# A change to a kernel

A Trainium2 kernel in Tile for eight cores. Each change is traced through the code before it is run; then its result is given, and at the end why.

## The reference

~~~python
import numpy as np
import jax
import jax.numpy as jnp
def _softmax(x, axis=-1):
    return jax.nn.softmax(x, axis=axis)
def _gelu(x):
    return jax.nn.gelu(x, approximate=True)
def _silu(x):
    return jax.nn.silu(x)
def _sigmoid(x):
    return jax.nn.sigmoid(x)
def _layernorm(x, axis=-1, eps=1e-05):
    m = jnp.mean(x, axis=axis, keepdims=True)
    v = jnp.var(x, axis=axis, keepdims=True)
    return (x - m) / jnp.sqrt(v + eps)
def _scatter_add(tgt, idx, src, axis=0):
    return tgt.at[idx].add(src)
def _segment_sum(src, seg, n):
    return jax.ops.segment_sum(src, seg, n)
kernel_name = 'mk_conv_preact_d1_conv_nchw256_r2_d849b3'
def setup_float32(seed: int=0):
    np.random.seed(seed)
    _w = jnp.asarray
    def _rec_inputs():
        import jax
        import jax.numpy as jnp
        _gk = jax.random.key(0)
        x = -0.0002091 + 1 * jax.random.normal(jax.random.fold_in(_gk, 1), (32, 128, 56, 56), jnp.float32)
        return x
    x = _rec_inputs()
    def _L0_conv_setup():
        import jax, jax.numpy as jnp
        import numpy as np
        THRESHOLD = 0.05
        def _quantize(weight, Wp, Wn):
            max_val = jnp.max(jnp.abs(weight))
            safe_max = jnp.where(max_val > 0, max_val, jnp.ones_like(max_val))
            w_norm = jnp.where(max_val > 0, weight / safe_max, weight)
            delta = THRESHOLD * jnp.max(jnp.abs(w_norm))
            tern = jnp.where(w_norm > delta, 1.0, jnp.where(w_norm < -delta, -1.0, 0.0)).astype(weight.dtype)
            wq = jnp.where(tern > 0, Wp[0] * tern, jnp.where(tern < 0, Wn[0] * tern, tern))
            return wq
        key = jax.random.key(0)
        k1, k2, k3 = jax.random.split(key, 3)
        x = jax.random.normal(k1, (32, 128, 56, 56), dtype=jnp.float32)
        weight = jax.random.normal(k2, (128, 128, 3, 3), dtype=jnp.float32) * 0.05
        bias = jax.random.normal(k3, (128,), dtype=jnp.float32) * 0.01
        Wp = jnp.ones((1,), dtype=jnp.float32)
        Wn = jnp.ones((1,), dtype=jnp.float32)
        return {'x': x, 'weight': weight, 'bias': bias, 'Wp': Wp, 'Wn': Wn}
    _L0_conv_all = _L0_conv_setup()
    _L0_conv_in = {k: v for k, v in _L0_conv_all.items() if k in ('weight', 'bias', 'Wp', 'Wn')}
    del _L0_conv_all
    return {'x': x, 'L0_conv_weight': _L0_conv_in['weight'], 'L0_conv_bias': _L0_conv_in['bias'], 'L0_conv_Wp': _L0_conv_in['Wp'], 'L0_conv_Wn': _L0_conv_in['Wn']}
def reference_float32(x, L0_conv_weight, L0_conv_bias, L0_conv_Wp, L0_conv_Wn):
    import jax
    import jax.numpy as jnp
    def _L0_conv_ref(x, weight, bias, Wp, Wn):
        import jax, jax.numpy as jnp
        import numpy as np
        THRESHOLD = 0.05
        def _quantize(weight, Wp, Wn):
            max_val = jnp.max(jnp.abs(weight))
            safe_max = jnp.where(max_val > 0, max_val, jnp.ones_like(max_val))
            w_norm = jnp.where(max_val > 0, weight / safe_max, weight)
            delta = THRESHOLD * jnp.max(jnp.abs(w_norm))
            tern = jnp.where(w_norm > delta, 1.0, jnp.where(w_norm < -delta, -1.0, 0.0)).astype(weight.dtype)
            wq = jnp.where(tern > 0, Wp[0] * tern, jnp.where(tern < 0, Wn[0] * tern, tern))
            return wq
        wq = _quantize(weight, Wp, Wn)
        out = jax.lax.conv_general_dilated(x, wq, window_strides=(1, 1), padding=((1, 1), (1, 1)), lhs_dilation=(1, 1), rhs_dilation=(1, 1), dimension_numbers=('NCHW', 'OIHW', 'NCHW'), feature_group_count=1)
        return out + bias[None, :, None, None]
    def _gn(v, G=32, eps=1e-05):
        B_, C_, H_, W_ = v.shape
        g = v.reshape(B_, G, C_ // G, H_, W_)
        m = jnp.mean(g, axis=(2, 3, 4), keepdims=True)
        s = jnp.var(g, axis=(2, 3, 4), keepdims=True)
        return ((g - m) / jnp.sqrt(s + eps)).reshape(v.shape)
    def _ln_c(v, eps=1e-06):
        m = jnp.mean(v, axis=1, keepdims=True)
        s = jnp.var(v, axis=1, keepdims=True)
        return (v - m) / jnp.sqrt(s + eps)
    def _ln_t(v, eps=1e-05):
        m = jnp.mean(v, axis=-1, keepdims=True)
        s = jnp.var(v, axis=-1, keepdims=True)
        return (v - m) / jnp.sqrt(s + eps)
    def _to_tokens(v):
        B_, C_, H_, W_ = v.shape
        return v.reshape(B_, C_, H_ * W_).transpose(0, 2, 1)
    def _from_tokens(t, like):
        B_, C_, H_, W_ = like.shape
        return t.transpose(0, 2, 1).reshape(B_, C_, H_, W_)
    x = x + _L0_conv_ref(_gn(x), L0_conv_weight, L0_conv_bias, L0_conv_Wp, L0_conv_Wn)
    return x
_drawn_inputs = setup_float32
def setup_float32(seed=0):
    import zlib
    import numpy as np
    out = dict(_drawn_inputs(seed))
    spreads = {}
    factors = {'L0_conv_bias': 174.019}
    for name, (base, spread) in spreads.items():
        noise = np.random.default_rng([zlib.crc32(name.encode()), seed]).standard_normal(out[name].shape)
        drawn = base * np.exp(spread * noise) if base else spread * noise
        out[name] = jnp.asarray(drawn.astype(out[name].dtype))
    for name, factor in factors.items():
        out[name] = (out[name] * factor).astype(out[name].dtype)
    return out
def setup_inputs():
    return {k: jnp.asarray(v).astype(jnp.bfloat16) for k, v in setup_float32(0).items()}
def reference(**inputs):
    out = reference_float32(**{k: v.astype(jnp.float32) for k, v in inputs.items()})
    return jax.tree.map(lambda v: v.astype(jnp.bfloat16), out)
~~~

## The kernel

This version passes the check below.

~~~python
import math
import numpy as np
import concourse.bass as bass
from concourse import mybir
from concourse.masks import make_identity
from concourse.libnrt import ArmIdentity, get_fabric
BF = mybir.dt.bfloat16
F32 = mybir.dt.float32
ACT = mybir.ActivationFunctionType
ALU = mybir.AluOpType
AX = mybir.AxisListType
ET = mybir.EngineType
N_CORES = 8
NS = 4
H = 56
HW = H * H
CH = 8 * H
NCH = HW // CH
PW = H + 2
EPS = 1e-5
THR = float(np.float32(0.05))
ACT_CHUNKS = (0, 4)
DVE_CHUNKS = tuple(c for c in range(NCH) if c not in ACT_CHUNKS)
UNITS = [[(0, 4), (4, 4)] + [(8 * i, 8) for i in range(1, 7)]] + [[(8 * i, 8) for i in range(7)]] * 3
ROUNDS = [(0, r, n) for r, n in UNITS[0]]
ROUNDS += [(1, 0, 16), (1, 16, 16), (1, 32, 24)]
ROUNDS += [(2, 0, 24), (2, 24, 32), (3, 0, 24), (3, 24, 32)]
SLOT = [0, 1, 2, 0]
DUMMY_A, DUMMY_B, DUMMY_C = 8, 8, 8
def input_shard_spec():
    return {"x": (("core_a", "core_b", "hbm"), None, None, None)}
_BY_LOGICAL = {}
def _chip(arm):
    if not _BY_LOGICAL:
        for k in range(128):
            a = ArmIdentity(k, n=128)
            _BY_LOGICAL[a.logical] = a.pa
    base = arm.logical - arm.logical % N_CORES
    return [_BY_LOGICAL[base + r] for r in range(N_CORES)]
def kernel(tc, ins, outs):
    nc = tc.nc
    x, w, bias = ins["x"], ins["L0_conv_weight"], ins["L0_conv_bias"]
    wp, wn = ins["L0_conv_Wp"], ins["L0_conv_Wn"]
    xv = x.rearrange("n c h w -> n c (h w)")
    ov = outs[0].rearrange("(r n) c h w -> n c r (h w)", n=NS)
    fabric = get_fabric()
    with tc.sbuf_pool(name="const", bufs=1) as cp, \
         tc.sbuf_pool(name="work", bufs=2) as wk, \
         tc.psum_pool(name="ps", bufs=5) as pp, \
         tc.psum_pool(name="ps1", bufs=1) as pt:
        xr = cp.tile([128, NS, HW], BF, name="xr")
        recv = cp.tile([128, 3, 7, HW], BF, name="recv")
        wraw = cp.tile([128, 128 * 9], BF, name="wraw")
        wq = cp.tile([128, 9, 128], BF, name="wq")
        wT = cp.tile([128, 9, 128], BF, name="wT")
        wb = cp.tile([128, 9, 128], BF, name="wb")
        wa = cp.tile([128, 9, 128], BF, name="wa")
        ident = cp.tile([128, 128], BF, name="ident")
        gm = cp.tile([128, 128], F32, name="gm")
        gm0 = cp.tile([128, 128], F32, name="gm0")
        biasb = cp.tile([128, 1], BF, name="biasb")
        wpn = cp.tile([128, 2], BF, name="wpn")
        wpnf = cp.tile([128, 2], F32, name="wpnf")
        biasf = cp.tile([128, 1], F32, name="biasf")
        epst = cp.tile([128, 1], F32, name="epst")
        thr2 = cp.tile([128, 2], F32, name="thr2")
        ones1 = cp.tile([1, 128], BF, name="ones1")
        junk = cp.tile([128, CH], BF, name="junk")
        mx = cp.tile([128, 1], BF, name="mx")
        m1 = cp.tile([1, 1], BF, name="m1")
        dpn = cp.tile([128, 2], F32, name="dpn")
        asum = cp.tile([128, len(ACT_CHUNKS), 2], F32, name="asum")
        xns = [cp.tile([128, PW * PW], BF, name=f"xn{i}") for i in range(2)]
        tp = pt.tile([128, 9, 128], BF, name="tp")
        sm = pt.tile([128, 512], F32, name="sm")
        def stats_chunk(st, j, i, c):
            nc.vector.bn_stats(out=st[:, i, :], in_=xr[:, j, c * CH:(c + 1) * CH])
        def stats_act(i):
            c = ACT_CHUNKS[i]
            xc = xr[:, 0, c * CH:(c + 1) * CH]
            nc.scalar.activation(out=junk[:], in_=xc, func=ACT.Identity, scale=1.0 / HW,
                                 accum_out=asum[:, i, 0:1])
            nc.scalar.activation(out=junk[:], in_=xc, func=ACT.Square, scale=1.0 / math.sqrt(HW),
                                 accum_out=asum[:, i, 1:2])
        def moments(j, st, n):
            mv = wk.tile([128, 2], F32, name="mv")
            nc.vector.bn_aggr(out=mv[:], in_=st[:, :n, :].rearrange("p a b -> p (a b)"))
            nc.vector.scalar_tensor_tensor(out=mv[:, 1:2], in0=mv[:, 0:1], scalar=mv[:, 0:1], in1=mv[:, 1:2],
                                           op0=ALU.mult, op1=ALU.add)
            return mv
        def coefs(gp):
            gs = wk.tile([128, 2], F32, name="gs")
            nc.vector.tensor_copy(gs[:], gp)
            ng = wk.tile([128, 4], F32, name="ng")
            nc.vector.scalar_tensor_tensor(out=ng[:, 0:1], in0=gs[:, 0:1], scalar=gs[:, 0:1], in1=gs[:, 1:2],
                                           op0=ALU.mult, op1=ALU.subtract)
            nc.scalar.activation(out=ng[:, 1:2], in_=ng[:, 0:1], func=ACT.Sqrt, bias=epst[:], scale=-1.0)
            nc.vector.reciprocal(out=ng[:, 2:3], in_=ng[:, 1:2])
            return gs, ng
        def nbias(gs, ng):
            nc.vector.scalar_tensor_tensor(out=ng[:, 3:4], in0=gs[:, 0:1], scalar=-1.0, in1=ng[:, 2:3],
                                           op0=ALU.mult, op1=ALU.mult)
        def xview(j):
            return xr[:, j, :].rearrange("p (h w) -> p h w", w=H)
        def pad(j):
            return xns[j % 2][:].rearrange("p (h w) -> p h w", w=PW)
        def norm_act(j, ng, a, b):
            nc.scalar.activation(out=pad(j)[:, 1 + a:1 + b, 1:57], in_=xview(j)[:, a:b, :], func=ACT.Identity,
                                 bias=ng[:, 3:4], scale=ng[:, 2:3])
        def conv(j, r, n):
            ps = pp.tile([128, 8, H], F32, name="cps")
            for k in range(9):
                kh, kw = divmod(k, 3)
                nc.tensor.matmul(ps[:, :n, :], lhsT=wq[:, k, :], rhs=pad(j)[:, r + kh:r + kh + n, kw:kw + H],
                                 start=(k == 0), stop=(k == 8))
            return ps
        def evac(j, r, n, ps):
            xc = xr[:, j, r * H:(r + n) * H]
            nc.vector.scalar_tensor_tensor(out=xc, in0=ps[:, :n, :].rearrange("p a b -> p (a b)"),
                                           scalar=biasf[:], in1=xc, op0=ALU.add, op1=ALU.add)
        def dummy(n):
            for _ in range(n):
                nc.tensor.matmul(sm[:, 256:384], lhsT=ident[:], rhs=ident[:], start=True, stop=True)
        with tc.manual_schedule(engines={ET.PE, ET.DVE, ET.Activation, ET.SP}):
            def ld(eng, a, b):
                eng.dma_start(out=xr[:, 0, a * CH:b * CH], in_=xv[0, :, a * CH:b * CH])
            nc.sync.dma_start(out=wraw[:], in_=w.rearrange("o i a b -> o (i a b)"))
            ld(nc.scalar, 0, 1)
            ld(nc.sync, 1, 3)
            ld(nc.scalar, 3, 5)
            ld(nc.sync, 5, 7)
            with nc.allow_non_contiguous_dma(reason="tiny parameter vectors"):
                nc.sync.dma_start(out=wpn[:, 0:1], in_=wp.rearrange("(c o) -> c o", o=1).to_broadcast([128, 1]))
                nc.sync.dma_start(out=wpn[:, 1:2], in_=wn.rearrange("(c o) -> c o", o=1).to_broadcast([128, 1]))
                nc.sync.dma_start(out=biasb[:], in_=bias.rearrange("(c o) -> c o", o=1))
            for j in range(1, NS):
                nc.sync.dma_start(out=xr[:, j, :], in_=xv[j, :, :])
            make_identity(nc, ident[:])
            nc.vector.memset(epst[:], EPS)
            nc.vector.memset(gm[:], 0.25)
            gv = gm[:].rearrange("p (g u) -> p g u", u=4)
            nc.gpsimd.affine_select(out=gv, in_=gv, pattern=[[-4, 32], [0, 4]], compare_op=ALU.is_ge,
                                    fill=0.0, base=0, channel_multiplier=1)
            nc.gpsimd.affine_select(out=gv, in_=gv, pattern=[[4, 32], [0, 4]], compare_op=ALU.is_ge,
                                    fill=0.0, base=3, channel_multiplier=-1)
            nc.scalar.activation(out=dpn[:, 0:1], in_=epst[:], func=ACT.Sqrt)
            nc.vector.memset(thr2[:, 0:1], THR)
            nc.vector.memset(thr2[:, 1:2], -THR)
            nc.vector.memset(ones1[:], 1.0)
            for t in xns:
                nc.vector.memset(t[:, 0:PW + 1], 0.0)
                nc.vector.memset(t[:, PW * PW - PW - 1:PW * PW], 0.0)
                edge = t[:, 2 * PW - 1:2 * PW - 1 + 56 * PW].rearrange("p (h w) -> p h w", w=PW)
                nc.vector.memset(edge[:, :, 0:2], 0.0)
            nc.vector.tensor_scalar(out=gm0[:], in0=gm[:], scalar1=len(DVE_CHUNKS) / NCH, scalar2=None, op0=ALU.mult)
            wv = wraw[:].rearrange("o (i k) -> o i k", k=9)
            for k in range(9):
                nc.tensor.transpose(tp[:, k, :], wv[:, :, k], ident[:])
            nc.vector.tensor_reduce(out=mx[:], in_=wraw[:], axis=AX.X, op=ALU.max, apply_absolute_value=True)
            st = wk.tile([128, NCH, 6], F32, name="st")
            stats_chunk(st, 0, 0, DVE_CHUNKS[0])
            stats_chunk(st, 0, 1, DVE_CHUNKS[1])
            stats_chunk(st, 0, 2, DVE_CHUNKS[2])
            stats_act(0)
            nc.scalar.copy(wT[:], tp[:])
            stats_chunk(st, 0, 3, DVE_CHUNKS[3])
            dummy(DUMMY_A)
            nc.tensor.matmul(sm[0:1, 0:128], lhsT=mx[:], rhs=ident[:], start=True, stop=True)
            dummy(DUMMY_B)
            nc.vector.reduce_max(out=m1[:], in_=sm[0:1, 0:128], axis=AX.X)
            nc.tensor.matmul(sm[:, 128:129], lhsT=ones1[:], rhs=m1[:], start=True, stop=True)
            dummy(DUMMY_C)
            stats_act(1)
            nc.scalar.copy(wpnf[:], wpn[:])
            nc.scalar.copy(biasf[:], biasb[:])
            for i in range(4, len(DVE_CHUNKS)):
                stats_chunk(st, 0, i, DVE_CHUNKS[i])
            nc.vector.tensor_tensor(out=dpn[:], in0=sm[:, 128:129].to_broadcast([128, 2]), in1=thr2[:], op=ALU.mult)
            mv = moments(0, st, len(DVE_CHUNKS))
            gp = sm[:, 130:132]
            for i in range(len(ACT_CHUNKS)):
                nc.tensor.matmul(gp, lhsT=gm[:], rhs=asum[:, i, :], start=(i == 0), stop=False)
            nc.tensor.matmul(gp, lhsT=gm0[:], rhs=mv[:], start=False, stop=True)
            def quant(a, b):
                nc.vector.tensor_scalar(out=wb[:, a:b, :], in0=wT[:, a:b, :], scalar1=dpn[:, 1:2],
                                        scalar2=wpnf[:, 1:2], op0=ALU.is_lt, op1=ALU.mult)
                nc.vector.tensor_scalar(out=wa[:, a:b, :], in0=wT[:, a:b, :], scalar1=dpn[:, 0:1],
                                        scalar2=wpnf[:, 0:1], op0=ALU.is_gt, op1=ALU.mult)
                nc.vector.tensor_tensor(out=wq[:, a:b, :], in0=wa[:, a:b, :], in1=wb[:, a:b, :], op=ALU.subtract)
            quant(0, 3)
            gs, ng = coefs(gp)
            nc.vector.tensor_scalar(out=pad(0)[:, 1:7, 1:57], in0=xview(0)[:, 0:6, :], scalar1=gs[:, 0:1],
                                    scalar2=ng[:, 2:3], op0=ALU.subtract, op1=ALU.mult)
            nbias(gs, ng)
            quant(3, 9)
            for a, b in [(6, 17), (17, 33), (33, 49), (49, 56)]:
                norm_act(0, ng, a, b)
            for j in range(NS):
                units = UNITS[j]
                todo = list(range(NCH))
                for u, (r, n) in enumerate(units):
                    ps = conv(j, r, n)
                    evac(j, r, n, ps)
                    if j + 1 == NS:
                        continue
                    if u == 0:
                        st = wk.tile([128, NCH, 6], F32, name="st")
                    if u >= len(units) - 7:
                        for c in todo[:2]:
                            stats_chunk(st, j + 1, c, c)
                        todo = todo[2:]
                    if u == len(units) - 4:
                        mv = moments(j + 1, st, NCH)
                    if u == len(units) - 3:
                        gp = sm[:, 132 + 2 * j:134 + 2 * j]
                        nc.tensor.matmul(gp, lhsT=gm[:], rhs=mv[:], start=True, stop=True)
                        gs, ng = coefs(gp)
                        nbias(gs, ng)
                        norm_act(j + 1, ng, 0, 28)
                        norm_act(j + 1, ng, 28, 56)
        groups = [list(range(N_CORES))]
        pid = nc.sync.partition_id()
        half = [(1, 4), (4, 8)]
        def px(r, n):
            return slice(r * H, (r + n) * H)
        for part in range(2):
            rounds = [t for t in ROUNDS if t[0] // 2 == part]
            used = sorted({SLOT[j] for j, _, _ in rounds})
            with tc.collective(replica_groups=groups, sems=2 * len(rounds), alternate_barrier_sems=True,
                               shared_outs=[recv[:, s, :, :] for s in used]) as cc:
                cc.wait_entry_barrier(synchronizes=[])
                for arm in tc.SwitchCoreId([ET.Pool], n=128):
                    rk = arm.logical % N_CORES
                    peers = _chip(arm)
                    root = peers[0]
                    masks = [fabric.get_dma_mask(p.rid, int(p.se_id), root.rid, int(root.se_id)) for p in peers]
                    for k, (j, r, n) in enumerate(rounds):
                        if rk == 0:
                            for h, (lo, hi) in enumerate(half):
                                inc = sum(m.bit_count() for m in masks[lo:hi])
                                cc.wait_inc(cc.sems[2 * k + h], inc,
                                            acquire=[recv[:, SLOT[j], lo - 1:hi - 1, px(r, n)]])
                        else:
                            h = 0 if rk < half[0][1] else 1
                            cc.remote_dma(recv[:, SLOT[j], rk - 1, px(r, n)], xr[:, j, px(r, n)],
                                          remote_sem=cc.sems[2 * k + h], pid=root.pnc, routing_id=root.rid,
                                          dma_engine_mask=masks[rk])
            with tc.manual_schedule(engines={ET.SP}):
                with tc.If(pid == 0):
                    for j, r, n in rounds:
                        nc.sync.dma_start(out=ov[j, :, 0, px(r, n)], in_=xr[:, j, px(r, n)])
                        for lo, hi in half:
                            nc.sync.dma_start(out=ov[j, :, lo:hi, px(r, n)],
                                              in_=recv[:, SLOT[j], lo - 1:hi - 1, px(r, n)])
~~~

## The check

Each version is built for the chip and then run in the instruction-level simulator with its race detector on. The run must end, and the outputs must be finite and agree with the reference within bounds. A version can fail by a data race, a semaphore race, a deadlock, NaN or inf, wrong values, a read of memory that it has not written, or a refusal by the build. The simulator fills memory that was never written with NaN and refuses most reads of bytes that still belong to an earlier tile. Tile gives a tile its slot at its first write; tiles of one tag take their slots in the order in which the code first writes them, while other ready work may be reordered; a deadlock over slots is found when the kernel is built.

## Change 1, to the kernel above

~~~diff
--- before.py
+++ after.py
@@ -19,14 +19,15 @@
 PW = H + 2
 EPS = 1e-5
 THR = float(np.float32(0.05))
-ACT_CHUNKS = (0, 4)
-DVE_CHUNKS = tuple(c for c in range(NCH) if c not in ACT_CHUNKS)
-UNITS = [[(0, 4), (4, 4)] + [(8 * i, 8) for i in range(1, 7)]] + [[(8 * i, 8) for i in range(7)]] * 3
+N_ACT = 5
+N_DVE = NCH - N_ACT
+UNITS = [[(0, 5), (5, 5), (10, 6)] + [(8 * i, 8) for i in range(2, 7)]] + [[(8 * i, 8) for i in range(7)]] * 3
 ROUNDS = [(0, r, n) for r, n in UNITS[0]]
-ROUNDS += [(1, 0, 16), (1, 16, 16), (1, 32, 24)]
-ROUNDS += [(2, 0, 24), (2, 24, 32), (3, 0, 24), (3, 24, 32)]
+ROUNDS += [(j, r, n) for j in (1, 2) for r, n in ((0, 16), (16, 16), (32, 16), (48, 8))]
+ROUNDS += [(3, r, n) for r, n in ((0, 16), (16, 16), (32, 24))]
 SLOT = [0, 1, 2, 0]
-DUMMY_A, DUMMY_B, DUMMY_C = 8, 8, 8
+PART = [0, 0, 0, 1]
+DUMMY_A, DUMMY_B, DUMMY_C = 2, 12, 12
 def input_shard_spec():
     return {"x": (("core_a", "core_b", "hbm"), None, None, None)}
 _BY_LOGICAL = {}
@@ -58,43 +59,51 @@
         ident = cp.tile([128, 128], BF, name="ident")
         gm = cp.tile([128, 128], F32, name="gm")
         gm0 = cp.tile([128, 128], F32, name="gm0")
+        gmb = cp.tile([128, 128], BF, name="gmb")
+        gsel = cp.tile([128, 32], F32, name="gsel")
+        diag = cp.tile([128, 128], BF, name="diag")
+        onesb = cp.tile([128, 128], BF, name="onesb")
         biasb = cp.tile([128, 1], BF, name="biasb")
         wpn = cp.tile([128, 2], BF, name="wpn")
         wpnf = cp.tile([128, 2], F32, name="wpnf")
         biasf = cp.tile([128, 1], F32, name="biasf")
         epst = cp.tile([128, 1], F32, name="epst")
         thr2 = cp.tile([128, 2], F32, name="thr2")
-        ones1 = cp.tile([1, 128], BF, name="ones1")
-        junk = cp.tile([128, CH], BF, name="junk")
-        mx = cp.tile([128, 1], BF, name="mx")
-        m1 = cp.tile([1, 1], BF, name="m1")
+        junk = cp.tile([128, 2 * CH], BF, name="junk")
+        mx = cp.tile([128, 1], F32, name="mx")
+        mall = cp.tile([128, 1], F32, name="mall")
         dpn = cp.tile([128, 2], F32, name="dpn")
-        asum = cp.tile([128, len(ACT_CHUNKS), 2], F32, name="asum")
+        asum = cp.tile([128, 2, 4], F32, name="asum")
         xns = [cp.tile([128, PW * PW], BF, name=f"xn{i}") for i in range(2)]
         tp = pt.tile([128, 9, 128], BF, name="tp")
         sm = pt.tile([128, 512], F32, name="sm")
+        warm = pp.tile([128, 8, H], F32, name="cps")[:].rearrange("p a b -> p (a b)")[:, 0:128]
+        xs = pp.tile([128, 8, H], F32, name="cps")[:, 0:2, :].rearrange("p a b -> p (a b)")
         def stats_chunk(st, j, i, c):
             nc.vector.bn_stats(out=st[:, i, :], in_=xr[:, j, c * CH:(c + 1) * CH])
-        def stats_act(i):
-            c = ACT_CHUNKS[i]
-            xc = xr[:, 0, c * CH:(c + 1) * CH]
-            nc.scalar.activation(out=junk[:], in_=xc, func=ACT.Identity, scale=1.0 / HW,
-                                 accum_out=asum[:, i, 0:1])
-            nc.scalar.activation(out=junk[:], in_=xc, func=ACT.Square, scale=1.0 / math.sqrt(HW),
-                                 accum_out=asum[:, i, 1:2])
-        def moments(j, st, n):
-            mv = wk.tile([128, 2], F32, name="mv")
-            nc.vector.bn_aggr(out=mv[:], in_=st[:, :n, :].rearrange("p a b -> p (a b)"))
+        def square_act(a, b, col):
+            nc.scalar.activation(out=junk[:, :(b - a) * CH], in_=xr[:, 0, a * CH:b * CH], func=ACT.Square,
+                                 scale=1.0 / math.sqrt(HW), accum_out=asum[:, 1, col:col + 1])
+        def sum_pe(c):
+            q = CH // 4
+            for i in range(4 * c, 4 * c + 4):
+                nc.tensor.matmul(xs, lhsT=gmb[:], rhs=xr[:, 0, i * q:(i + 1) * q], start=(i == 0),
+                                 stop=(i == 4 * N_ACT - 1))
+        def moments(mv, st, n):
+            nc.vector.bn_aggr(out=mv, in_=st[:, :n, :].rearrange("p a b -> p (a b)"))
             nc.vector.scalar_tensor_tensor(out=mv[:, 1:2], in0=mv[:, 0:1], scalar=mv[:, 0:1], in1=mv[:, 1:2],
                                            op0=ALU.mult, op1=ALU.add)
-            return mv
-        def coefs(gp):
+        def coefs(gp, parts, meanwhile=lambda: None):
             gs = wk.tile([128, 2], F32, name="gs")
-            nc.vector.tensor_copy(gs[:], gp)
+            if parts > 1:
+                nc.vector.tensor_reduce(out=gs[:], in_=gp.rearrange("p (a b) -> p a b", b=parts), axis=AX.X, op=ALU.add)
+            else:
+                nc.vector.tensor_copy(gs[:], gp)
             ng = wk.tile([128, 4], F32, name="ng")
             nc.vector.scalar_tensor_tensor(out=ng[:, 0:1], in0=gs[:, 0:1], scalar=gs[:, 0:1], in1=gs[:, 1:2],
                                            op0=ALU.mult, op1=ALU.subtract)
             nc.scalar.activation(out=ng[:, 1:2], in_=ng[:, 0:1], func=ACT.Sqrt, bias=epst[:], scale=-1.0)
+            meanwhile()
             nc.vector.reciprocal(out=ng[:, 2:3], in_=ng[:, 1:2])
             return gs, ng
         def nbias(gs, ng):
@@ -120,79 +129,95 @@
                                            scalar=biasf[:], in1=xc, op0=ALU.add, op1=ALU.add)
         def dummy(n):
             for _ in range(n):
-                nc.tensor.matmul(sm[:, 256:384], lhsT=ident[:], rhs=ident[:], start=True, stop=True)
-        with tc.manual_schedule(engines={ET.PE, ET.DVE, ET.Activation, ET.SP}):
+                nc.tensor.matmul(warm, lhsT=ident[:], rhs=ident[:], start=True, stop=True)
+        with tc.manual_schedule(engines={ET.PE, ET.DVE, ET.Activation, ET.SP, ET.Pool}):
             def ld(eng, a, b):
                 eng.dma_start(out=xr[:, 0, a * CH:b * CH], in_=xv[0, :, a * CH:b * CH])
+            def col(v):
+                return v.rearrange("(c o) -> c o", o=1)
             nc.sync.dma_start(out=wraw[:], in_=w.rearrange("o i a b -> o (i a b)"))
             ld(nc.scalar, 0, 1)
             ld(nc.sync, 1, 3)
             ld(nc.scalar, 3, 5)
-            ld(nc.sync, 5, 7)
             with nc.allow_non_contiguous_dma(reason="tiny parameter vectors"):
-                nc.sync.dma_start(out=wpn[:, 0:1], in_=wp.rearrange("(c o) -> c o", o=1).to_broadcast([128, 1]))
-                nc.sync.dma_start(out=wpn[:, 1:2], in_=wn.rearrange("(c o) -> c o", o=1).to_broadcast([128, 1]))
-                nc.sync.dma_start(out=biasb[:], in_=bias.rearrange("(c o) -> c o", o=1))
+                ld(nc.sync, 5, 6)
+                ld(nc.sync, 6, 7)
+                nc.sync.dma_start(out=wpn[:, 0:1], in_=col(wp).to_broadcast([128, 1]))
+                nc.sync.dma_start(out=wpn[:, 1:2], in_=col(wn).to_broadcast([128, 1]))
+                nc.sync.dma_start(out=biasb[:], in_=col(bias))
             for j in range(1, NS):
                 nc.sync.dma_start(out=xr[:, j, :], in_=xv[j, :, :])
+            nc.vector.memset(epst[:], EPS)
+            nc.vector.memset(gsel[:], 0.25)
             make_identity(nc, ident[:])
-            nc.vector.memset(epst[:], EPS)
-            nc.vector.memset(gm[:], 0.25)
-            gv = gm[:].rearrange("p (g u) -> p g u", u=4)
-            nc.gpsimd.affine_select(out=gv, in_=gv, pattern=[[-4, 32], [0, 4]], compare_op=ALU.is_ge,
+            nc.gpsimd.affine_select(out=gsel[:], in_=gsel[:], pattern=[[-4, 32]], compare_op=ALU.is_ge,
                                     fill=0.0, base=0, channel_multiplier=1)
-            nc.gpsimd.affine_select(out=gv, in_=gv, pattern=[[4, 32], [0, 4]], compare_op=ALU.is_ge,
+            nc.gpsimd.affine_select(out=gsel[:], in_=gsel[:], pattern=[[4, 32]], compare_op=ALU.is_ge,
                                     fill=0.0, base=3, channel_multiplier=-1)
+            gs4 = gsel[:].rearrange("p (g u) -> p g u", u=1).to_broadcast([128, 32, 4])
+            nc.gpsimd.tensor_copy(out=gm[:].rearrange("p (g u) -> p g u", u=4), in_=gs4)
+            nc.gpsimd.tensor_scalar(out=gm0[:], in0=gm[:], scalar1=N_DVE / NCH, scalar2=0.0, op0=ALU.mult, op1=ALU.add)
             nc.scalar.activation(out=dpn[:, 0:1], in_=epst[:], func=ACT.Sqrt)
             nc.vector.memset(thr2[:, 0:1], THR)
             nc.vector.memset(thr2[:, 1:2], -THR)
-            nc.vector.memset(ones1[:], 1.0)
+            nc.vector.memset(onesb[:], 1.0)
+            nc.vector.memset(asum[:], 0.0)
             for t in xns:
                 nc.vector.memset(t[:, 0:PW + 1], 0.0)
                 nc.vector.memset(t[:, PW * PW - PW - 1:PW * PW], 0.0)
                 edge = t[:, 2 * PW - 1:2 * PW - 1 + 56 * PW].rearrange("p (h w) -> p h w", w=PW)
                 nc.vector.memset(edge[:, :, 0:2], 0.0)
-            nc.vector.tensor_scalar(out=gm0[:], in0=gm[:], scalar1=len(DVE_CHUNKS) / NCH, scalar2=None, op0=ALU.mult)
             wv = wraw[:].rearrange("o (i k) -> o i k", k=9)
             for k in range(9):
                 nc.tensor.transpose(tp[:, k, :], wv[:, :, k], ident[:])
             nc.vector.tensor_reduce(out=mx[:], in_=wraw[:], axis=AX.X, op=ALU.max, apply_absolute_value=True)
+            nc.vector.tensor_scalar(out=diag[:], in0=ident[:], scalar1=mx[:], scalar2=None, op0=ALU.mult)
+            nc.scalar.copy(gmb[:].rearrange("p (g u) -> p g u", u=4), gs4)
+            square_act(0, 1, 1)
+            square_act(1, 3, 2)
+            square_act(3, 5, 3)
+            sum_pe(0)
+            nc.tensor.matmul(sm[:, 0:128], lhsT=onesb[:], rhs=diag[:], start=True, stop=True)
+            sum_pe(1)
+            sum_pe(2)
+            sum_pe(3)
+            sum_pe(4)
+            dummy(DUMMY_B)
+            nc.scalar.activation(out=junk[:, :CH // 4], in_=xs, func=ACT.Identity, scale=1.0 / HW,
+                                 accum_out=asum[:, 0, 1:2])
+            for a in range(0, 9, 3):
+                nc.scalar.copy(wT[:, a:a + 3, :], tp[:, a:a + 3, :])
+            nc.gpsimd.tensor_copy(out=wpnf[:], in_=wpn[:])
+            nc.scalar.copy(biasf[:], biasb[:])
             st = wk.tile([128, NCH, 6], F32, name="st")
-            stats_chunk(st, 0, 0, DVE_CHUNKS[0])
-            stats_chunk(st, 0, 1, DVE_CHUNKS[1])
-            stats_chunk(st, 0, 2, DVE_CHUNKS[2])
-            stats_act(0)
-            nc.scalar.copy(wT[:], tp[:])
-            stats_chunk(st, 0, 3, DVE_CHUNKS[3])
-            dummy(DUMMY_A)
-            nc.tensor.matmul(sm[0:1, 0:128], lhsT=mx[:], rhs=ident[:], start=True, stop=True)
-            dummy(DUMMY_B)
-            nc.vector.reduce_max(out=m1[:], in_=sm[0:1, 0:128], axis=AX.X)
-            nc.tensor.matmul(sm[:, 128:129], lhsT=ones1[:], rhs=m1[:], start=True, stop=True)
+            nc.vector.reduce_max(out=mall[:], in_=sm[:, 0:128], axis=AX.X)
+            stats_chunk(st, 0, 0, N_ACT)
+            nc.vector.tensor_tensor(out=dpn[:], in0=mall[:].to_broadcast([128, 2]), in1=thr2[:], op=ALU.mult)
+            stats_chunk(st, 0, 1, N_ACT + 1)
+            moments(asum[:, :, 0], st, N_DVE)
+            gp = sm[:, 128:136]
+            gp4 = gp.rearrange("p (a b) -> p a b", b=4)
+            nc.tensor.matmul(gp4[:, :, 1:4], lhsT=gm[:], rhs=asum[:, :, 1:4], start=True, stop=True)
+            nc.tensor.matmul(gp4[:, :, 0], lhsT=gm0[:], rhs=asum[:, :, 0], start=True, stop=True)
             dummy(DUMMY_C)
-            stats_act(1)
-            nc.scalar.copy(wpnf[:], wpn[:])
-            nc.scalar.copy(biasf[:], biasb[:])
-            for i in range(4, len(DVE_CHUNKS)):
-                stats_chunk(st, 0, i, DVE_CHUNKS[i])
-            nc.vector.tensor_tensor(out=dpn[:], in0=sm[:, 128:129].to_broadcast([128, 2]), in1=thr2[:], op=ALU.mult)
-            mv = moments(0, st, len(DVE_CHUNKS))
-            gp = sm[:, 130:132]
-            for i in range(len(ACT_CHUNKS)):
-                nc.tensor.matmul(gp, lhsT=gm[:], rhs=asum[:, i, :], start=(i == 0), stop=False)
-            nc.tensor.matmul(gp, lhsT=gm0[:], rhs=mv[:], start=False, stop=True)
-            def quant(a, b):
+            def below(a, b):
                 nc.vector.tensor_scalar(out=wb[:, a:b, :], in0=wT[:, a:b, :], scalar1=dpn[:, 1:2],
                                         scalar2=wpnf[:, 1:2], op0=ALU.is_lt, op1=ALU.mult)
+            def above(a, b):
                 nc.vector.tensor_scalar(out=wa[:, a:b, :], in0=wT[:, a:b, :], scalar1=dpn[:, 0:1],
                                         scalar2=wpnf[:, 0:1], op0=ALU.is_gt, op1=ALU.mult)
+            def ternary(a, b):
                 nc.vector.tensor_tensor(out=wq[:, a:b, :], in0=wa[:, a:b, :], in1=wb[:, a:b, :], op=ALU.subtract)
-            quant(0, 3)
-            gs, ng = coefs(gp)
+            below(0, 3)
+            above(0, 3)
+            ternary(0, 3)
+            gs, ng = coefs(gp, 4, lambda: below(3, 9))
             nc.vector.tensor_scalar(out=pad(0)[:, 1:7, 1:57], in0=xview(0)[:, 0:6, :], scalar1=gs[:, 0:1],
                                     scalar2=ng[:, 2:3], op0=ALU.subtract, op1=ALU.mult)
             nbias(gs, ng)
-            quant(3, 9)
+            above(3, 9)
+            ternary(3, 6)
+            ternary(6, 9)
             for a, b in [(6, 17), (17, 33), (33, 49), (49, 56)]:
                 norm_act(0, ng, a, b)
             for j in range(NS):
@@ -210,11 +235,12 @@
                             stats_chunk(st, j + 1, c, c)
                         todo = todo[2:]
                     if u == len(units) - 4:
-                        mv = moments(j + 1, st, NCH)
+                        mv = wk.tile([128, 2], F32, name="mv")
+                        moments(mv[:], st, NCH)
                     if u == len(units) - 3:
-                        gp = sm[:, 132 + 2 * j:134 + 2 * j]
+                        gp = sm[:, 136 + 2 * j:138 + 2 * j]
                         nc.tensor.matmul(gp, lhsT=gm[:], rhs=mv[:], start=True, stop=True)
-                        gs, ng = coefs(gp)
+                        gs, ng = coefs(gp, 1)
                         nbias(gs, ng)
                         norm_act(j + 1, ng, 0, 28)
                         norm_act(j + 1, ng, 28, 56)
@@ -224,7 +250,7 @@
         def px(r, n):
             return slice(r * H, (r + n) * H)
         for part in range(2):
-            rounds = [t for t in ROUNDS if t[0] // 2 == part]
+            rounds = [t for t in ROUNDS if PART[t[0]] == part]
             used = sorted({SLOT[j] for j, _, _ in rounds})
             with tc.collective(replica_groups=groups, sems=2 * len(rounds), alternate_barrier_sems=True,
                                shared_outs=[recv[:, s, :, :] for s in used]) as cc:
@@ -247,8 +273,15 @@
                                           dma_engine_mask=masks[rk])
             with tc.manual_schedule(engines={ET.SP}):
                 with tc.If(pid == 0):
+                    def out_cross(j, r, n):
+                        lo, hi = half[1]
+                        nc.sync.dma_start(out=ov[j, :, lo:hi, px(r, n)], in_=recv[:, SLOT[j], lo - 1:hi - 1, px(r, n)])
+                    late = None
                     for j, r, n in rounds:
+                        lo, hi = half[0]
                         nc.sync.dma_start(out=ov[j, :, 0, px(r, n)], in_=xr[:, j, px(r, n)])
-                        for lo, hi in half:
-                            nc.sync.dma_start(out=ov[j, :, lo:hi, px(r, n)],
-                                              in_=recv[:, SLOT[j], lo - 1:hi - 1, px(r, n)])
+                        nc.sync.dma_start(out=ov[j, :, lo:hi, px(r, n)], in_=recv[:, SLOT[j], lo - 1:hi - 1, px(r, n)])
+                        if late:
+                            out_cross(*late)
+                        late = (j, r, n)
+                    out_cross(*late)
~~~

### Trace

1. The diff, in order.
 - Constants: `N_ACT = 5`, `N_DVE = 2`; `UNITS[0]` starts (0,5),(5,5),(10,6); `ROUNDS` is recut; `PART` is new; `DUMMY_A` is left without a use.
 - Tiles: `gmb`, `gsel`, `diag`, `onesb`, `mall` are new; `mx` becomes F32, `junk` doubles, `asum` becomes [128,2,4]; `warm` and `xs` are two tiles of PSUM tag `cps`.
 - Helpers: `square_act`, `sum_pe`, `moments(mv, st, n)`, `coefs` with a reduction and a `meanwhile` hook.
 - Prologue: Pool joins the manual schedule; masks are built from `gsel`; maximum through `diag`; statistics split over PE, ACT and DVE; `quant` is split in three.
 - Main loop: `gp` moves to `sm[:, 136 + 2 * j:138 + 2 * j]`.
 - Collectives: rounds by `PART`; cross-half output DMAs are delayed by one round.

2. Units. 5 + 5 + 6 = 16 rows, then five units of 8 make 56. There are eight units, the same count as before. For j = 0, statistics run from u = 1: chunks 0-1, 2-3, 4-5, then 6 at u = 4, and `moments` is emitted at u = 4 after that chunk. All seven slots of `st` are written. n is at most 8, so [8,56] F32 is 1792 bytes, inside one bank.

3. PSUM space. `tp` is 9*128*2 = 2304 bytes, two banks; `sm` is one; five `cps` make eight. `warm` and `xs` add no bank but hold two of the five slots. Could a conv wait for ever for a slot? `xs` is written first in `sum_pe(0)`, `warm` first in `dummy(DUMMY_B)`, and the convs only after. The last `warm` access is `dummy(DUMMY_C)` and the last `xs` access is the Identity activation. Both precede the first conv on their own queues and need no conv. The fourth conv therefore gets a slot, by these releases or by `evac` of the first.

4. Engine order, checked for a cycle. PE: transposes, `sum_pe(0)`, maximum matmul, `sum_pe(1..4)`, dummies, two `gp` matmuls. ACT: Sqrt, `gmb` copy, three squares, Identity on `xs`, `wT` copies, `biasf`. DVE: memsets, `mx`, `diag`, `reduce_max`, statistics. Pool: identity, two selects, `gm`, `gm0`, `wpnf`.
 `sum_pe(0)` needs `gmb` from ACT, which needs `gsel` from Pool, which needs a DVE memset placed before everything else. Identity on ACT needs only PE work that depends on the loads and `gmb`. `reduce_max` needs the maximum matmul, which needs `diag`, earlier on DVE. The `gp` matmuls need ACT's `asum` columns and DVE's moments, neither of which needs them. No cycle closes.

5. Group masks. `gsel[p, g]` starts at 0.25; the selects keep p - 4g >= 0 and 3 - p + 4g >= 0, that is g = p // 4. `gs4` repeats each column four times, shape [128,32,4], matching the outputs of the Pool copy into `gm` and the ACT copy into `gmb`. 0.25 is exact in bf16. `gm0` is `gm` times 2/7. Every Pool operand is in SBUF.

6. Mean on PE. `q` = 112; i runs 0..19, reading columns 0..2239, which is chunks 0-4. `xs` is `[:, 0:2, :]`, 2*56 = 112 wide. `start=(i == 0)` and `stop` at i = 19. Does the maximum matmul between trips destroy the open group? It targets `sm`, another bank, and the Trainium skill (PSUM) states that a starting matmul clears bits of its own 2 KiB bank only. The group survives. ACT then sums with scale 1/HW into `asum[:, 0, 1:2]`, already a group average.

7. `asum` contents: the memset zeroes all eight columns; ACT writes [1,1], [1,2], [1,3] and [0,1]; DVE writes [0,0] and [1,0] through `asum[:, :, 0]`. The columns [0,2] and [0,3] stay zero, so no NaN is read. ACT's squares cover chunks 0, 1-2 and 3-4; `junk[:, :(b - a) * CH]` reaches 896, its full width.

8. `gp`. `gp4[:, :, 1:4]` takes `gm` times [128,2,3]; averaging an already equal group mean leaves it unchanged. `gp4[:, :, 0]` takes `gm0` times the DVE moments, weight 2/7. Both use `start=True` in one bank: is the first result lost? The second clears bits, not data, and writes only columns 0 and 4 of the eight. Nothing accumulates afterwards, so all eight hold data. `coefs(gp, 4, ...)` reduces [128,2,4] over the last axis to mean and mean square. Finite and right.

9. DVE moments: chunks 5 and 6 go to `st` slots 0 and 1, and `st[:, :2, :]` is aggregated. The in-place step adds mean squared to the variance over strided F32 columns of one tile, same partitions. Legal.

10. Threshold. `diag` = `ident` times `mx`; `mx` is the maximum of bf16 magnitudes, so the bf16 diagonal is exact. `onesb` transposed times `diag` puts `mx[n]` in column n on every partition. `reduce_max` gives the global maximum in `mall`, F32. `dpn` is ±0.05 times it, written after the ACT warm-up of column 0.

11. Bank sharing in `sm`. PE can be ready for the first `gp` matmul while DVE still reads `sm[:, 0:128]`. Would that collide? Both accesses belong to the one tile `sm`, and Tile serializes two engines' same-bank accesses within a tensor. It closes there. `sm` columns end at 142 of 512.

12. Quantizing. `below`, `above` and `ternary` cover 0-3, then 3-9 in pieces; `below(3, 9)` runs inside `coefs` before `above(3, 9)`. `wq` taps 3-6 and 6-9 are both written. `wpnf` comes from Pool after both `wpn` DMAs; `wT` has three thirds covering 0..8. All written before `conv`.

13. First conv with n = 5 reads padded rows 0..6; DVE fills 1..6 and row 0 is zeroed. The second reads 5..11, from `norm_act(6, 17)`. `evac(0, 5, 5)` overwrites image rows 5..9 after those reads, by tracked dependencies.

14. SBUF. `xr` 25088, `recv` 131712, five weight tiles 11520, `xns` 13456, `junk` 1792, small matrices about 2200: roughly 186 KB, well under the limit of about 208 KiB.

15. Rounds. j = 0 has 8, j = 1 and 2 have 4 each (16+16+16+8 = 56), j = 3 has 3 (16+16+24 = 56). Part 0 holds 16 rounds and 32 semaphores, part 1 three and 6; formerly 22 and 8. Thirty-eight fit beside 27 in the 256 of a core, as the Trainium skill counts them; any smaller limit in the collective's allocator is not shown. Each `cc.sems[2 * k + h]` still has one wait and its own senders.

16. Slots of `recv`. Part 0 uses 0, 1, 2 once each, so no slot repeats within it. Part 1 reuses slot 0 for j = 3. Could a peer overwrite it while core 0's part-0 output DMA still reads? That output is emitted before the second collective, whose `shared_outs` names slot 0 and which peers pass only after `wait_entry_barrier`. This ordering rests on that call, whose body is not printed.

17. Outputs. For each round core 0 stores its own image and ranks 1-3, then the previous round's ranks 4-7; the last `out_cross(*late)` flushes. All 16 and all 3 rounds are stored once, with `acquire` ranges identical to the read ranges.

18. Weighing. No certain fault appears. The riskiest new accesses are the two starting matmuls interleaved in `gp` and the accumulation in `xs` across a foreign matmul; both close by bank and by disjoint columns. What remains is an allocator limit on 32 collective semaphores or a builder check on a strided operand, neither supported by a line. The forecast is a pass.

Verdict before the run: it passes the check (chance of passing: 82 in 100).

### Result

The version passed the check.

## Why change 1 passed

A near version gave wrong values:

~~~text
AssertionError: relative error 4.558498e-01 > 2e-2
assert 0.45584977797163667 < 0.02
~~~

From that version to this one (the hunks that bear on the fault; 3 others are left out):

~~~diff
--- before.py
+++ after.py
@@ -59,5 +59,7 @@
         ident = cp.tile([128, 128], BF, name="ident")
         gm = cp.tile([128, 128], F32, name="gm")
+        gm0 = cp.tile([128, 128], F32, name="gm0")
         gmb = cp.tile([128, 128], BF, name="gmb")
+        gsel = cp.tile([128, 32], F32, name="gsel")
         diag = cp.tile([128, 128], BF, name="diag")
         onesb = cp.tile([128, 128], BF, name="onesb")
@@ -81,5 +84,5 @@
         def square_act(a, b, col):
             nc.scalar.activation(out=junk[:, :(b - a) * CH], in_=xr[:, 0, a * CH:b * CH], func=ACT.Square,
-                                 scale=1.0 / math.sqrt(N_DVE * CH), accum_out=asum[:, 1, col:col + 1])
+                                 scale=1.0 / math.sqrt(HW), accum_out=asum[:, 1, col:col + 1])
         def sum_pe(c):
             q = CH // 4
@@ -138,19 +141,21 @@
             ld(nc.scalar, 3, 5)
             with nc.allow_non_contiguous_dma(reason="tiny parameter vectors"):
+                ld(nc.sync, 5, 6)
+                ld(nc.sync, 6, 7)
                 nc.sync.dma_start(out=wpn[:, 0:1], in_=col(wp).to_broadcast([128, 1]))
                 nc.sync.dma_start(out=wpn[:, 1:2], in_=col(wn).to_broadcast([128, 1]))
-                ld(nc.sync, 5, 6)
-                ld(nc.scalar, 6, 7)
                 nc.sync.dma_start(out=biasb[:], in_=col(bias))
             for j in range(1, NS):
                 nc.sync.dma_start(out=xr[:, j, :], in_=xv[j, :, :])
+            nc.vector.memset(epst[:], EPS)
+            nc.vector.memset(gsel[:], 0.25)
             make_identity(nc, ident[:])
-            nc.vector.memset(epst[:], EPS)
-            nc.vector.memset(gmb[:], 0.25)
-            gv = gmb[:].rearrange("p (g u) -> p g u", u=4)
-            nc.gpsimd.affine_select(out=gv, in_=gv, pattern=[[-4, 32], [0, 4]], compare_op=ALU.is_ge,
+            nc.gpsimd.affine_select(out=gsel[:], in_=gsel[:], pattern=[[-4, 32]], compare_op=ALU.is_ge,
                                     fill=0.0, base=0, channel_multiplier=1)
-            nc.gpsimd.affine_select(out=gv, in_=gv, pattern=[[4, 32], [0, 4]], compare_op=ALU.is_ge,
+            nc.gpsimd.affine_select(out=gsel[:], in_=gsel[:], pattern=[[4, 32]], compare_op=ALU.is_ge,
                                     fill=0.0, base=3, channel_multiplier=-1)
+            gs4 = gsel[:].rearrange("p (g u) -> p g u", u=1).to_broadcast([128, 32, 4])
+            nc.gpsimd.tensor_copy(out=gm[:].rearrange("p (g u) -> p g u", u=4), in_=gs4)
+            nc.gpsimd.tensor_scalar(out=gm0[:], in0=gm[:], scalar1=N_DVE / NCH, scalar2=0.0, op0=ALU.mult, op1=ALU.add)
             nc.scalar.activation(out=dpn[:, 0:1], in_=epst[:], func=ACT.Sqrt)
             nc.vector.memset(thr2[:, 0:1], THR)
@@ -168,14 +173,16 @@
             nc.vector.tensor_reduce(out=mx[:], in_=wraw[:], axis=AX.X, op=ALU.max, apply_absolute_value=True)
             nc.vector.tensor_scalar(out=diag[:], in0=ident[:], scalar1=mx[:], scalar2=None, op0=ALU.mult)
+            nc.scalar.copy(gmb[:].rearrange("p (g u) -> p g u", u=4), gs4)
             square_act(0, 1, 1)
             square_act(1, 3, 2)
-            square_act(3, 4, 3)
+            square_act(3, 5, 3)
             sum_pe(0)
+            nc.tensor.matmul(sm[:, 0:128], lhsT=onesb[:], rhs=diag[:], start=True, stop=True)
             sum_pe(1)
-            nc.tensor.matmul(sm[:, 0:128], lhsT=onesb[:], rhs=diag[:], start=True, stop=True)
             sum_pe(2)
             sum_pe(3)
+            sum_pe(4)
             dummy(DUMMY_B)
-            nc.scalar.activation(out=junk[:, :CH // 4], in_=xs, func=ACT.Identity, scale=1.0 / (N_DVE * CH),
+            nc.scalar.activation(out=junk[:, :CH // 4], in_=xs, func=ACT.Identity, scale=1.0 / HW,
                                  accum_out=asum[:, 0, 1:2])
             for a in range(0, 9, 3):
@@ -184,33 +191,32 @@
             nc.scalar.copy(biasf[:], biasb[:])
             st = wk.tile([128, NCH, 6], F32, name="st")
-            nc.vector.tensor_scalar(out=gm[:], in0=gmb[:], scalar1=N_DVE / NCH, scalar2=None, op0=ALU.mult)
             nc.vector.reduce_max(out=mall[:], in_=sm[:, 0:128], axis=AX.X)
+            stats_chunk(st, 0, 0, N_ACT)
             nc.vector.tensor_tensor(out=dpn[:], in0=mall[:].to_broadcast([128, 2]), in1=thr2[:], op=ALU.mult)
-            for i in range(N_DVE):
-                stats_chunk(st, 0, i, N_ACT + i)
+            stats_chunk(st, 0, 1, N_ACT + 1)
             moments(asum[:, :, 0], st, N_DVE)
             gp = sm[:, 128:136]
-            nc.tensor.matmul(gp, lhsT=gm[:], rhs=asum[:].rearrange("p a b -> p (a b)"), start=True, stop=True)
+            gp4 = gp.rearrange("p (a b) -> p a b", b=4)
+            nc.tensor.matmul(gp4[:, :, 1:4], lhsT=gm[:], rhs=asum[:, :, 1:4], start=True, stop=True)
+            nc.tensor.matmul(gp4[:, :, 0], lhsT=gm0[:], rhs=asum[:, :, 0], start=True, stop=True)
             dummy(DUMMY_C)
-            def below(a):
-                nc.gpsimd.tensor_scalar(out=wb[:, a:a + 3, :], in0=wT[:, a:a + 3, :], scalar1=dpn[:, 1:2],
+            def below(a, b):
+                nc.vector.tensor_scalar(out=wb[:, a:b, :], in0=wT[:, a:b, :], scalar1=dpn[:, 1:2],
                                         scalar2=wpnf[:, 1:2], op0=ALU.is_lt, op1=ALU.mult)
-            def above(a):
-                nc.vector.tensor_scalar(out=wa[:, a:a + 3, :], in0=wT[:, a:a + 3, :], scalar1=dpn[:, 0:1],
+            def above(a, b):
+                nc.vector.tensor_scalar(out=wa[:, a:b, :], in0=wT[:, a:b, :], scalar1=dpn[:, 0:1],
                                         scalar2=wpnf[:, 0:1], op0=ALU.is_gt, op1=ALU.mult)
-            def ternary(a):
-                nc.vector.tensor_tensor(out=wq[:, a:a + 3, :], in0=wa[:, a:a + 3, :], in1=wb[:, a:a + 3, :],
-                                        op=ALU.subtract)
-            for a in range(0, 9, 3):
-                below(a)
-            above(0)
-            ternary(0)
-            gs, ng = coefs(gp, 4, lambda: above(3))
+            def ternary(a, b):
+                nc.vector.tensor_tensor(out=wq[:, a:b, :], in0=wa[:, a:b, :], in1=wb[:, a:b, :], op=ALU.subtract)
+            below(0, 3)
+            above(0, 3)
+            ternary(0, 3)
+            gs, ng = coefs(gp, 4, lambda: below(3, 9))
             nc.vector.tensor_scalar(out=pad(0)[:, 1:7, 1:57], in0=xview(0)[:, 0:6, :], scalar1=gs[:, 0:1],
                                     scalar2=ng[:, 2:3], op0=ALU.subtract, op1=ALU.mult)
             nbias(gs, ng)
-            ternary(3)
-            above(6)
-            ternary(6)
+            above(3, 9)
+            ternary(3, 6)
+            ternary(6, 9)
             for a, b in [(6, 17), (17, 33), (33, 49), (49, 56)]:
                 norm_act(0, ng, a, b)
~~~

The weak place is the group mask, which two stages share. Image 0 needs weight 2/7 on its DVE moments; images 1 to 3 use `lhsT=gm[:], rhs=mv[:]`, whose `mv` already covers all seven chunks, so `gm` must stay at 0.25. The passing version writes the scaled copy elsewhere: `out=gm0[:], in0=gm[:], scalar1=N_DVE / NCH`. It uses `gm0` only for column 0 of `gp4` and scales the ACT sums by `1.0 / HW`.

The near version instead wrote `out=gm[:], in0=gmb[:], scalar1=N_DVE / NCH`. Its ACT sums carried `1.0 / (N_DVE * CH)`, so image 0 balanced: 3/7 × 1/1344 = 1/3136. The later images had their moments multiplied by 3/7. The mean is near zero, so the variance came out at about 3/7 and the normalized image was enlarged by √(7/3) = 1.5275. An error of 0.5275 on three images of four is 0.5275 × √0.75 = 0.4568 relative to the convolution; the message gives 0.4558, and the bias and residual account for a little of the denominator. The arithmetic identifies the cause; no run isolates that line. The rule, that all the weights on one image's statistics together sum to one, comes from the code and reference.

The trace in hindsight. The forecast was right. Step 5, with `gm` at 0.25 and `gm0` at 2/7, and steps 6 to 8 settle image 0. No step followed `gm` to images 1 to 3, where the near version broke, so step 18's "riskiest new accesses" missed that place.

Step 4: "a DVE memset placed before everything else" is false: the `epst` memset precedes `gsel`'s. Its "needs only PE work that depends on the loads and `gmb`" is false too: `sum_pe(1)` to `sum_pe(4)` stand behind the maximum matmul on PE, so the Identity activation also waits for `diag` from DVE. `diag` needs only `wraw` and `ident`, so the order still has no cycle.

Step 13: the second conv's padded rows 5 and 6 come from the DVE `tensor_scalar`, which fills rows 1..6; `norm_act(0, ng, 6, 17)` supplies only rows 7..11 of that read.

Steps 15 and 16 left the semaphore limit and the barrier body open. The pass settles that 32 semaphores build and that the simulator found no race over slot 0; it settles nothing about the chip.

To carry over. When a partial-statistics weight is folded into a shared averaging mask, follow every later use of that mask and check that its inputs need the same weight.
